# A change to a kernel

A Trainium2 kernel in raw Bass. Each change is traced through the code before it is run; then its result is given, and at the end why.

## The inputs

From the reference program:

~~~python
kernel_name = 'mk_xattn_ffn_d1_seqx_r8_828e6c'
~~~

The reference program's inputs, by name, type and shape:

~~~text
x: float32 [64, 128, 128]
ctx_768: float32 [64, 77, 96]
L0_xattn_q_w: float32 [128, 128]
L0_xattn_q_b: float32 [128]
L0_xattn_kv_w: float32 [96, 256]
L0_xattn_kv_b: float32 [256]
L0_xattn_proj_w: float32 [128, 128]
L0_xattn_proj_b: float32 [128]
L0_ffn_gamma: float32 [128]
L0_ffn_beta: float32 [128]
L0_ffn_router_w: float32 [8, 128]
L0_ffn_W1: float32 [8, 128, 512]
L0_ffn_W2: float32 [8, 512, 128]
~~~

## The kernel

This version passes the check below. Parts that the changes do not touch are left out, as marked.

~~~python
from contextlib import ExitStack
import concourse.bass as bass
from concourse import mybir
F = mybir.dt.float32
R = mybir.dt.float32r
U32 = mybir.dt.uint32
ALU = mybir.AluOpType
ACT = mybir.ActivationFunctionType
AX = mybir.AxisListType
NB, S, D = 64, 128, 128
CS, CD = 77, 96
H, HD = 16, 8
E, FF = 8, 512
# ... lines 14 to 31 stand in the diff
    def __getitem__(self, name):
        if name not in self.made:
            self.made[name] = self.ctx.enter_context(self.nc.semaphore("s_" + name))
        return self.made[name]
class Waiter:
    def __init__(self, eng, sems):
        self.eng, self.sems, self.met = eng, sems, {}
    def wait_ge(self, name, value):
        if value > self.met.get(name, 0):
            self.met[name] = value
# ... lines 42 to 64 stand in the diff
            out += [("SW", c, j)] + gap(5 if c < NC - 4 else 2)
        return out
    def table(k):
# ... lines 68 to 74 stand in the diff
    def put(step):
        if step:
            out.append(step)
            if step[:1] == ("TP",) and step[2] == 16:
                if blocks:
                    scatters.extend(("SW", step[1], j) for j in range(8))
                else:
                    tails[2] += gap(3) + rows(step[1])
            if step[:1] == ("TP",) and step[2] == 13 and step[1] in COUNTED:
                tails[3] += counted(step[1])
# ... lines 85 to 127 stand in the diff
    results = []
    for step in expert_steps():
# ... lines 130 to 135 left out
        if step[0] == "M1":
            late = step[1] >= 10 and step[2] == 3
            for _ in range(2 if late else 1):
                if scatters:
                    put(scatters.pop(0))
                elif results and step[1] >= 2 + results[0][1]:
                    put(results.pop(0))
        if step[0] == "YT" and step[1] == NBLK - 1:
# ... lines 144 to 151 stand in the diff
        late = late or step[0] == "BT"
        if step[0] in BANKED:
            k = 2 if late else n % 3
            uses[step] = (k, taken[k])
# ... lines 156 to 161 stand in the diff
def expert_steps():
    out = [("BX", 0), ("BW1", 0), ("BW2", 0), ("BX", 1), ("BW1", 1), ("BW2", 1), ("BX", 2), ("BW1", 2), ("BW2", 2), ("BT", 0)]
# ... lines 164 to 201 left out
def xattn_moe(nc, x, ctx_in, qw, qb, kw, kb, vw, vb, pw, pb, gam, bet, rwT, W1, W2, ident, sel, one24, iota, cst, tok, spare, out):
    st = ExitStack()
    with st:
        sems = Sems(nc, st)
        def tile(ctx, name, shape, dt=F, n=1):
            ts = [ctx.enter_context(nc.sbuf_tensor(f"{name}_{i}" if n > 1 else name, shape, dt)) for i in range(n)]
            return ts[0] if n == 1 else ts
# ... lines 209 to 222 left out
        idf = tile(st, "idf", [128, 128])
# ... lines 224 to 228 left out
        xh = tile(st, "xh", [128, 4, 128], F, 2)
        xTf = tile(st, "xTf", [128, TC])
        x1 = tile(st, "x1", [128, 4, 128], F, 3)
# ... lines 232 to 235 left out
        rs = tile(st, "rs", [128, 3, 4], F, 2)
        ve = tile(st, "ve", [128, 3, 4], F, 2)
        ng = tile(st, "ng", [128, 2, 4], F, 2)
# ... lines 239 to 255 left out
        near, mid = tile(st, "near", [128, 8]), tile(st, "mid", [128, 8])
# ... lines 257 to 274 left out
        sa = ExitStack()
        qwf = tile(sa, "qwf", [128, 128])
        kwf = tile(sa, "kwf", [CD, 128])
        vwf = tile(sa, "vwf", [CD, 128])
# ... lines 279 to 302 stand in the diff
        cum = cum1, tile(sb, "cum2", [128, 24, 24])
        xnb = tile(sb, "xnb", [128, TC], F, 2)
        gh, gl = tile(sb, "gh", [128, TC], R, 2), tile(sb, "gl", [128, TC], R, 2)
        sf = tile(sb, "sf", [128, TC], F, 3)
        sh = tile(sb, "sh", [128, TC], R, 6)
        sl = tile(sb, "sl", [128, TC], R, 6)
        w1 = [ws[:, 0:2, :]] + [t[:, :, :] for t in tile(sb, "w1o", [128, 2, 512], R, 2)]
# ... lines 310 to 315 left out
        rr = tile(sb, "rr", [128, NC, TC])
# ... lines 317 to 323 stand in the diff
            n += step[0] == "SC"
            m += step[0] == "M1"
            scored[step], layered[step] = n, m
# ... lines 327 to 333 stand in the diff
        rows_res = res.rearrange("b n d -> (b n) d")
        def bank(*step):
            s, n = uses[step]
            return pm[s], f"pm{s}", n
        def freed(*step):
            s, n = uses[step]
            return f"pm{s}", n + 1
        qc_done = lambda c, g: freed("QG", c, g)
# ... lines 342 to 344 left out
        def _(eng):
            w = Waiter(eng, sems)
# ... lines 347 to 358 stand in the diff
                    w.wait_ge("cT", c - 2)
# ... lines 360 to 364 left out
            def XT(c):
# ... lines 366 to 368 left out
            def KD(p):
# ... lines 370 to 372 left out
                w.wait_ge("c_kd", s + 1)
# ... lines 374 to 397 stand in the diff
            def WL(e_):
# ... lines 399 to 402 left out
            def WS(e_, k):
# ... lines 404 to 415 left out
            def BX(u):
                if u not in at_row:
                    w.wait_ge("tab", 1 if u < K1 else 2)
                    top = min(u + 4, K1 if u < K1 else NBLK)
# ... lines 420 to 430 stand in the diff
            def BW1(u):
                w.wait_ge("wst", 16 * E)
# ... lines 433 to 451 stand in the diff
                load(y1[k][:, :], lines(ys[NB * S:2 * NB * S], c), f"cb{k}")
# ... lines 453 to 460 left out
            for dst, src in ((vwf[:, :], vw), (pwf[:, :], pw), (vbb[:, :], vb), (pbb[:, :], pb), (cols[:, 2:3], gam),
# ... lines 462 to 464 left out
                load(dst, src, "ld_v")
# ... lines 466 to 472 stand in the diff
            for k in range(4):
                w.wait_ge(f"so{k}", 16 * (NC // 4))
        @block.tensor
        def _(eng):
            w = Waiter(eng, sems)
            def three(dst, wh, wl, xh_, xl, name):
                eng.matmul(dst, wl, xh_, start=True, stop=False)
                eng.matmul(dst, wh, xh_, start=False, stop=False)
                eng.matmul(dst, wh, xl, start=False, stop=True).then_inc(sems[name], 1)
# ... lines 482 to 515 left out
                eng.matmul(t[:, :], selr[:, 4 + g, :], ql[:, :], start=False, stop=True).then_inc(sems["qc"], 1)
# ... lines 517 to 522 left out
                eng.matmul(t[:, 0:KC], selr[:, 12 + g, :], kl[:, :], start=False, stop=True).then_inc(sems["kc"], 1)
            def VP(c):
                w.wait_ge("ld_v", N_LDV)
                w.wait_ge(*freed("CT", c))
                t, s, n = bank("VP", c)
                w.wait_ge(s, n)
                for i in range(4):
# ... lines 530 to 581 stand in the diff
                w.wait_ge(s, n)
                for i in range(4):
                    ins = eng.transpose(t[:, i * 128:(i + 1) * 128], zz[c % 2][:, i, 0:128], idf[:, :])
                ins.then_inc(sems["zT"], 1)
            def RT(c):
# ... lines 587 to 611 left out
            def BT(u):
# ... lines 613 to 616 left out
                for q in range(4):
                    ins = eng.transpose(pm[1][:, q * 128:(q + 1) * 128], xb[u % 3][:, q, 0:128], idf[:, :])
                ins.then_inc(sems["bT"], 1)
            def M1(u, f):
                k = 4 * u + f
                w.wait_ge(f"w1{u % 3}", 16 * (u // 3 + 1))
# ... lines 623 to 636 stand in the diff
                fs = slice(f * 128, (f + 1) * 128)
                eng.matmul(t[:, :], w2[u % 3][:, 1, fs], sh[k % 6][:, :], start=(f == 0), stop=False)
                eng.matmul(t[:, :], w2[u % 3][:, 0, fs], sh[k % 6][:, :], start=False, stop=False)
                eng.matmul(t[:, :], w2[u % 3][:, 0, fs], sl[k % 6][:, :], start=False, stop=(f == 3)).then_inc(sems["M2"], 1)
# ... lines 641 to 658 left out
        def _(eng):
# ... lines 660 to 692 left out
            def QG(c, g):
                if g % 2 == 0:
                    return
# ... lines 696 to 737 stand in the diff
                w.wait_ge("ld_v", N_LDV)
                w.wait_ge("rt", c - 1)
                eng.activation(xn[c % 2][:, :], t[:, :], ACT.Identity, bias=cols[:, 3:4],
                               scale=cols[:, 2:3]).then_inc(sems[s], 1)
            def LE(c):
                w.wait_ge(*freed("RT", c))
                eng.activation(sm[c % 2][:, 1, :, :], sm[c % 2][:, 0, :, :], ACT.Exp, scale=1.0 / TEMP).then_inc(sems["r2"], 1)
            def WS(e_, k):
                s = e_ % 2
                w.wait_ge(f"wr{s}", 32 * (e_ // 2 + 1))
# ... lines 748 to 754 stand in the diff
            def M1(u, f):
                k = 4 * u + f
# ... lines 757 to 765 stand in the diff
                w.wait_ge("yT", u)
                w.wait_ge("M2", 4 * u + 4)
                w.wait_ge("yX", u - 1)
                eng.copy(yT[u % 2][:, :], (pm[0], po)[u % 2][:, :]).then_inc(sems["yT"], 1)
# ... lines 770 to 777 stand in the diff
        @block.vector
        def _(eng):
            w = Waiter(eng, sems)
            def stats(c, k, src, *i4):
                if c >= 1:
                    w.wait_ge(f"mv{k}", 4 * c)
                for i in i4:
                    eng.bn_stats(bst[:, k, i, :], src[:, i, :]).then_inc(sems[f"bst{k}"], 1)
            def aggr(c, k):
                w.wait_ge(f"bst{k}", 4 * c + 4)
                if c >= 2:
                    w.wait_ge(f"rs{k}", c - 1)
                    w.wait_ge(f"nm_{k}", c - 1)
# ... lines 791 to 800 stand in the diff
                t, s, _ = bank("QP", c)
                w.wait_ge("qh", c + 1)
                w.wait_ge("qc", 4 * c)
                eng.scalar_tensor_tensor(ql[:, :], t[:, :], cols[:, 0:1], qh[:, :].bitcast(F), ALU.add, ALU.subtract).then_inc(sems[s], 1)
            def KL(c):
                t, s, _ = bank("KP", c)
# ... lines 807 to 809 left out
            def QG(c, g):
                if g % 2:
                    return
# ... lines 813 to 821 stand in the diff
                w.wait_ge("v", c + 1)
# ... lines 823 to 863 stand in the diff
# ... lines 864 to 873 left out
                eng.tensor_reduce(s4[c % 2][:, 0, :], logits(c), AX.X, ALU.max).then_inc(sems["router"], 1)
# ... lines 875 to 877 left out
                                  ALU.subtract).then_inc(sems[bank("RT", c)[1]], 1)
# ... lines 879 to 883 left out
                    eng.tensor_reduce(r[:, 1, :], p[:, 1, :, :], AX.X, ALU.add).then_inc(sems["router"], 1)
                elif k == 1:
                    ready(c, "r3")
                    eng.reciprocal(r[:, 2, :], r[:, 1, :]).then_inc(sems["router"], 1)
# ... lines 888 to 890 left out
                                      ALU.mult).then_inc(sems["router"], 1)
# ... lines 892 to 894 left out
                        eng.max(m8[b][:, i, :], p[:, 2, i, :]).then_inc(sems["router"], 1)
# ... lines 896 to 898 left out
                        eng.max_index(i8[b][:, i, :], m8[b][:, i, :], p[:, 2, i, :]).then_inc(sems["router"], 1)
                elif k == 7:
                    ready(c, "r7")
                    eng.tensor_copy(if8[b][:, :, :], i8[b][:, :, :]).then_inc(sems["router"], 1)
# ... lines 903 to 907 left out
                                      ALU.is_equal).then_inc(sems["router"], 1)
# ... lines 909 to 911 left out
                    eng.tensor_tensor(msk[:, 2:6, :], oh[b][:, 0, :, :], oh[b][:, 1, :, :], ALU.add).then_inc(sems["router"], 1)
# ... lines 913 to 918 left out
                    eng.tensor_tensor(msum[:, 2:6, :], msk[:, 2:6, :], msk[:, 1:5, :], ALU.add).then_inc(sems["router"], 1)
# ... lines 920 to 922 left out
                                             ALU.add).then_inc(sems["router"], 1)
# ... lines 924 to 929 left out
                    eng.tensor_scalar(tokf[(c + 1) % 2][:, :], tokf[b][:, :], float(TC), None, ALU.add).then_inc(sems["router"], 1)
# ... lines 931 to 946 left out
                                      ALU.mult).then_inc(sems["router"], 1)
# ... lines 948 to 950 left out
                                      ALU.add).then_inc(sems["router"], 1)
# ... lines 952 to 972 left out
            def TA(k, j):
# ... lines 974 to 976 left out
                step = lambda ins: ins.then_inc(sems["ta"], 1)
# ... lines 978 to 984 stand in the diff
                        step(eng.tensor_scalar(line[1][:, 1:2], p512[:, :], float(K1 * BLK), None, ALU.add))
# ... lines 986 to 1026 left out
            def TE(k):
                t, s, _ = bank("TM", k)
# ... lines 1029 to 1032 left out
                eng.tensor_copy(ebi[:, lo:hi], v[:, :, 1]).then_inc(sems["tab"], 1)
# ... lines 1034 to 1040 stand in the diff
                eng.tensor_tensor(w8[:, :, :, :], xb[u % 3][:, :, 128:144].rearrange("p q (a e) -> p q a e", a=2),
                                  tab[:, u, 2:10].unsqueeze(1).unsqueeze(1).to_broadcast([128, 4, 2, 8]), ALU.mult).then_inc(sems["w8"], 1)
                w.wait_ge("xnb", u + 1)
                w.wait_ge("M1", 4 * (u - 1))
                eng.tensor_copy(gh[s][:, :], xnb[s][:, :]).then_inc(sems["gh"], 1)
                w.wait_ge("gh", u + 1)
                eng.tensor_tensor(gl[s][:, :], xnb[s][:, :], gh[s][:, :].bitcast(F), ALU.subtract).then_inc(sems["gl"], 1)
# ... lines 1048 to 1076 left out
            def YA(c):
# ... lines 1078 to 1081 left out
                w.wait_ge("rr", 16 * NC)
                eng.tensor_tensor(y0[k][:, :], y1[k][:, :], rr[:, c, :], ALU.add).then_inc(sems["yr"], 1)
# ... lines 1084 to 1090 stand in the diff
            eng.memset(msum[:, 0:2, :], 0.0).then_inc(sems["c_v"], 1)
            eng.memset(mcum[:, 0, :], 0.0).then_inc(sems["c_v"], 1)
            for i in range(2):
                eng.memset(past[i][:, 0:1], 1.0).then_inc(sems["c_v"], 1)
                eng.memset(upto[i][:, 0:1], 0.0).then_inc(sems["c_v"], 1)
            eng.memset(past[1][:, 25:26], 0.0).then_inc(sems["c_v"], 1)
            eng.memset(span[0][:, 0:8], 0.0).then_inc(sems["c_v"], 1)
            w.wait_ge("ld_v", N_LDV)
            eng.tensor_scalar(tsum[0][:, :], eoff[:, :], 1.0 / 128, None, ALU.mult).then_inc(sems["tsum"], 1)
            stages = {"A0": A0, "A1": A1, "A2": A2, "QL": QL, "KL": KL,
# ... lines 1101 to 1106 left out
        def _(eng):
# ... lines 1108 to 1114 stand in the diff
                                      ALU.mult).then_inc(sems[name], 1)
            def A2(c):
# ... lines 1117 to 1120 left out
                eng.tensor_scalar(ng[b][:, 0, :], mv[b][:, 0, :, 0], -1.0, None, ALU.mult).then_inc(sems["nm_0"], 1)
                w.wait_ge("ve0", c + 1)
                eng.tensor_tensor(rs[b][:, 0, :], ve[b][:, 0, :], nhalf[:, 0, :], ALU.pow).then_inc(sems["rs0"], 1)
# ... lines 1124 to 1137 stand in the diff
                w.wait_ge("zz", 4 * (c - 1))
                w.wait_ge("xr", 4 * (c - 1))
                eng.tensor_scalar(ve[b][:, 1, :], mv[b][:, 1, :, 1], EPS, None, ALU.add).then_inc(sems["ve1"], 1)
# ... lines 1141 to 1217 left out
def kernel(**inputs):
# ... lines 1219 to 1238 left out
    for name, a in args:
        a = np.ascontiguousarray(a)
        arrays[f"in_{name}"] = a
        aps.append(nc.dram_tensor(f"in_{name}", a.shape, mybir.dt.from_np(a.dtype), kind="ExternalInput").ap())
# ... lines 1243 to 1246 left out
~~~

## The check

Each version is built for the chip and then run in the instruction-level simulator with its race detector on. The run must end, and the outputs must be finite and agree with the reference within bounds. A version can fail by a data race, a semaphore race, a deadlock, NaN or inf, wrong values, a read of memory that it has not written, or a refusal by the build. The simulator fills memory that was never written with NaN and refuses most reads of bytes that still belong to an earlier tile. The race detector takes semaphore waits and drains, with what follows from them, as order. Queue order serves between TensorE's matmuls and transposes, except in the row-tile case below; on another engine it does not order a compute instruction's write after an earlier compute instruction's read, whatever the distance. It also counts as data races, when nothing orders them, two engines on one PSUM bank and 32-partition quadrant, reads included; two matmuls from different row tiles of one tiling mode into one bank and quadrant; and two Pool instructions in which different Q7 cores both read or both write the same 16 partitions, the cores being counted from each operand's start partition. A wait on an engine's compute instruction covers its earlier compute instructions. Most reads of SBUF or PSUM bytes last written under another tensor's name are refused, padding included.

## Change 1, to the kernel above

~~~diff
--- before.py
+++ after.py
@@ -14,18 +14,19 @@
 BLK = 512
 NBLK = (2 * NB * S + E * (BLK - 1)) // BLK
 AREA = NB * S + BLK
-K1 = 18
+K1 = 16
 NYO = 8
 ROW = 144
 NC = NB // 4
+NP = NB // 2
 TC = 4 * S
 KC = 4 * CS
 SCALE = float(HD) ** -0.5
 EPS = 1e-5
 TEMP = 1.5
-N_LDW, N_LDV, N_CV = 6 * 16, 13 * 16, 15
+N_LDW, N_LDV, N_CV = 6 * 16, 13 * 16, 21
 ONE_EPS, EPS_EPS = 1.0 + EPS, EPS * EPS
-SLOTS = "SC0 Pv2 ST0 ON SC1 Pv3 ST1 MT SC2 ST2 PR Pu0 OT SC3 ST3 Pu1"
+SLOTS = "ST0 EX00 SC00 EX01 SC01 PV SC02 SC03 OE ON ST1 EX10 SC10 EX11 SC11 OT SC12 SC13 MT PR ND"
 class Sems:
     def __init__(self, nc, ctx):
         self.nc, self.ctx, self.made = nc, ctx, {}
@@ -42,23 +43,22 @@
             self.eng.wait_ge(self.sems[name], value)
 def stage_order():
     at = lambda c, *names: [(n, c) for n in names] if 0 <= c < NC else []
-    gap = lambda n: [None] * n
-    def front(c0, i):
-        c, n = c0 + 1, c0 + 2
-        if i == 0:
-            return at(c, "CT", "XT", "XP") + [None]
-        if i == 1:
-            return at(c, "KP") + [None] + at(c, "KL", "QP") + [None] + at(c, "QL") + at(n, "LX") + [None]
-        if i == 2:
-            two = [("KG", c, 0), ("KG", c, 1), ("KG", c, 2), ("KG", c, 3), ("QG", c, 0), ("QG", c, 1)]
-            return (two if 0 <= c < NC else []) + at(n, "A0", "A1", "A2")
-        two = [("QG", c, 2), ("QG", c, 3)]
-        return (two if 0 <= c < NC else []) + at(c, "VP") + at(n, "XH")
+    gap = lambda n: [None] * int(n)
+    def front(s):
+        k, odd = divmod(s, 2)
+        if odd:
+            c = k + 1
+            kg = [("KG", c, g) for g in range(4)] + [("KD", 2 * c)] if 0 <= c < NC else []
+            qg = [("QG", c, g) for g in range(4)] if 0 <= c < NC else []
+            return at(k + 2, "XH") + kg + at(k + 2, "XP") + qg
+        c = k + 1
+        return (([("KD", 2 * k + 1)] if 0 <= k < NC else []) + at(c, "CT", "XT") + gap(1) + at(c, "KP") + gap(1) + at(c, "KL", "QP") + gap(c < NC - 1) + at(c, "QL")
+                + at(k, "VP") + at(k + 2, "A0", "A1", "A2") + at(k + 3, "LX"))
     def norms(c):
         return at(c, "B0", "B1", "B2") + gap(22) + at(c, "B3", "XR") + gap(12) + at(c, "ZT", "XS") + gap(4)
     def router(c):
-        return (at(c, "RT") + gap(3) + at(c, "LT") + gap(1) + at(c, "LS") + gap(2) + at(c, "LE") + gap(3)
-                + [("TP", c, k) for k in range(13)] + gap(1) + at(c, "RK") + gap(2) + [("TP", c, k) for k in range(13, 17)])
+        return (at(c, "RT") + gap(1) + at(c, "LT", "LS") + gap(3) + at(c, "LE") + gap(3)
+                + [("TP", c, k) for k in range(13)] + gap(1) + at(c, "RK") + gap(1) + [("TP", c, k) for k in range(13, 17)])
     def rows(c):
         out = []
         for j in range(8):
@@ -68,7 +68,7 @@
         return ([("TA", k, j) for j in range(13)] + gap(3) + [("TM", k), ("TE", k)] + [("TA", k, j) for j in range(13, 18) if k == 1])
     def counted(c):
         i = COUNTED.index(c)
-        return ([("PD",)] if c == NC - 1 else []) + [("TN", i, j) for j in range(3)] + {NC - 4: table(1), NC - 1: table(2)}.get(c, [])
+        return ([("PD",)] if c == NC - 1 else []) + [("TN", i, j) for j in range(3)] + {NC - 5: table(1), NC - 1: table(2)}.get(c, [])
     tails = [[], [], [], []]
     out, blocks = [], False
     scatters = []
@@ -85,43 +85,42 @@
     def go():
         for steps in tails:
             put(steps.pop(0) if steps else None)
-    ok = lambda b: 0 <= b < NB
-    for t in range(-8, NB + 4):
-        c0, i = divmod(t, 4)
-        if i == 1 and 0 <= c0 - 2 < NC:
-            tails[0] += norms(c0 - 2)
-        if i == 1 and 0 <= c0 - 3 < NC:
-            tails[1] += router(c0 - 3)
-        if t >= 4 and t % 6 == 4 and t // 6 < E:
-            put(("WL", t // 6))
-        if t >= 5 and t % 6 in (5, 0) and (t - 5) // 6 < E:
-            put(("WS", (t - 5) // 6, 0 if t % 6 == 5 else 1))
-        near = front(c0, i)
+    def routed(c):
+        turned = tails[0].index(("ZT", c)) if ("ZT", c) in tails[0] else -4
+        tails[1].extend(gap(max(turned + 4 - len(tails[1]), 0)) + router(c))
+    ok = lambda p: 0 <= p < NP
+    for s in range(-6, NP + 4):
+        k, odd = divmod(s, 2)
+        if odd and 0 <= k - 2 < NC - 1:
+            tails[0] += norms(k - 2)
+        if odd and 0 <= k - 3 < NC - 2:
+            routed(k - 3)
+        if s >= 2 and s % 3 == 2 and s // 3 < E:
+            put(("WL", s // 3))
+        if s >= 4 and s % 3 in (1, 2) and (s - 4) // 3 < E:
+            put(("WS", (s - 4) // 3, s % 3 - 1))
         steps = []
-        if t % 2 == 1 and ok(t + 1):
-            put(("KD", (t + 1) // 2))
-        if t % 2 == 0 and ok(t):
-            steps.append(("QD", t // 2))
-        of = {"SC": ("SC", t), "ST": ("ST", t - 2), "Pv": ("PV", t - 3), "Pu": ("PV", t - 2), "ON": ("ON", t - 4),
-              "MT": ("MT", t - 1), "PR": ("PR", t - 4), "OT": ("OT", t - 3)}
-        for s in SLOTS.split():
-            name, b = of[s[:2]]
-            if ok(b):
-                steps.append((name, b, int(s[2:])) if s[2:] else (name, b))
+        for name in SLOTS.split():
+            p = s - {"ST": 1, "EX": 1, "SC": 0, "PV": 2, "OE": 2, "OT": 2, "ON": 3, "PR": 3, "MT": 0, "ND": 0}[name[:2]]
+            if ok(p):
+                steps.append((name[:2], p, *(int(d) for d in name[2:])))
+        near = front(s)
         n = max(len(steps), 1)
         fed = 0
         for k in range(n):
             if k < len(steps):
                 put(steps[k])
+                go()
             while near and fed < len(near) * (k + 1) // n:
                 put(near[fed])
+                go()
                 fed += 1
-            go()
         for step in near[fed:]:
             put(step)
-    tails[1] += gap(max(len(tails[0]) - len(tails[1]), 0) + 3) + router(NC - 2)
+            go()
+    routed(NC - 2)
     tails[0] += norms(NC - 1)
-    tails[1] += gap(max(len(tails[0]) - len(tails[1]), 0) + 5) + router(NC - 1)
+    routed(NC - 1)
     blocks = True
     scatters += [step for step in tails[2] if step]
     tails[2] = []
@@ -144,8 +143,8 @@
             for step in results:
                 put(step)
     return out
-COUNTED = (7, 11, 12, 15)
-BANKED = ("XT", "QP", "CT", "KP", "QG", "KG", "VP", "MT", "OT", "ON", "PR", "ZT", "RT", "RK", "TM")
+COUNTED = (7, 10, 11, 15)
+BANKED = ("SC", "XT", "QP", "CT", "KP", "QG", "KG", "VP", "MT", "OT", "ON", "PR", "ZT", "RT", "RK", "TM")
 def bank_uses(order):
     uses, taken, n, late = {}, [0, 0, 0], 0, False
     for step in order:
@@ -156,6 +155,7 @@
             taken[k] += 1
             n += 1
     return uses, taken
+NX = 6
 LAG = 3
 SHARED = 10
 FIRST_SUM = 29
@@ -279,24 +279,23 @@
         pwf = tile(sa, "pwf", [128, 128])
         vbb = tile(sa, "vbb", [CS, 128])
         pbb = tile(sa, "pbb", [128, 128])
-        xin = tile(sa, "xin", [128, 4, 128], F, 4)
+        xin = tile(sa, "xin", [128, 4, 128], F, NX)
         cin = tile(sa, "cin", [CS, 4, CD], F, 3)
         cf = tile(sa, "cf", [CD, KC], F, 2)
         qh, ql = tile(sa, "qs", [128, TC], R, 2)
         kh, kl = tile(sa, "ks", [128, KC], R, 2)
         qc = tile(sa, "qc", [128, 4, 4, S], R, 2)
         kc = tile(sa, "kc", [128, 4, 4, CS], R, 2)
-        qd = tile(sa, "qd", [128, 2, 4, 4, S], R, 2)
         kd = tile(sa, "kd", [128, 2, 4, 4, CS], R, 2)
-        v9 = tile(sa, "v9", [CS, 4 * H, 9], F, 2)
-        P = tile(sa, "P", [CS, 4 * S], F, 4)
-        mx = tile(sa, "mx", [128, 16], F, 2)
-        nm = tile(sa, "nm", [16, 128], R, 2)
+        v18 = tile(sa, "v18", [CS, 2, 2, H, 18], F, 2)
+        P = tile(sa, "P", [CS, 4, 4, S], F, 4)
+        mx = tile(sa, "mx", [128, 32], F, 2)
+        nm = tile(sa, "nm", [32, 128], R, 2)
         osb = tile(sa, "osb", [128, 4, 128], F, 2)
-        rd = tile(sa, "rd", [128, 16], F, 2)
-        on = tile(sa, "on", [128, 128], F, 2)
+        rd = tile(sa, "rd", [128, 2, H], F, 2)
+        on = tile(sa, "on", [128, 2, 128], F, 2)
         wr = tile(sa, "wr", [128, 2, 512], F, 2)
-        oT = tile(sa, "oT", [128, 128], F, 2)
+        oT = tile(sa, "oT", [128, 2, 128], F, 2)
         sa.close()
         sb = ExitStack()
         xb = [xb0] + tile(sb, "xb", [128, 4, ROW], F, 2)
@@ -317,7 +316,8 @@
         y0, y1 = tile(sb, "y0", [128, TC], F, 4), tile(sb, "y1", [128, TC], F, 4)
         sb.close()
         pt = lambda name, n: [st.enter_context(nc.psum_tensor(f"{name}{i}", [128, 512], F)) for i in range(n)]
-        pm, ps, pT, po = pt("pm", 3), pt("ps", 2), pt("pt", 2), pt("po", 1)[0]
+        pm, po = pt("pm", 3), pt("po", 1)[0]
+        pT = st.enter_context(nc.psum_tensor("pt", [128, 4, 512], F))
         order = stage_order()
         scored, layered, n, m = {}, {}, 0, 0
         for step in order:
@@ -327,7 +327,7 @@
         uses, taken_a = bank_uses(order)
         before = bank_uses(order[:order.index(("BT", 0))])[1]
         flat = lambda t: t[:, :, :].rearrange("p a b -> p (a b)")
-        hid = ps + pT
+        hid = [pT[:, k, :] for k in range(4)]
         W2v = W2.rearrange("e (k p) d -> e p k d", p=128)
         lines = lambda a, c: a[TC * c:TC * (c + 1), :].rearrange("(p q) d -> p (q d)", p=128)
         rows_out = out.rearrange("b n d -> (b n) d")
@@ -347,12 +347,12 @@
             def load(dst, src, name):
                 eng.dma_start(dst, src).then_inc(sems[name], 16)
             def x_load(c):
-                load(xin[c % 4][:, :, :], x[4 * c:4 * c + 4].rearrange("b n d -> n b d"), f"lx{c % 4}")
+                load(xin[c % NX][:, :, :], x[4 * c:4 * c + 4].rearrange("b n d -> n b d"), f"lx{c % NX}")
             def c_load(c):
                 load(cin[c % 3][:, :, :], ctx_in[4 * c:4 * c + 4].rearrange("b m d -> m b d"), f"lc{c % 3}")
             def LX(c):
-                if c >= 4:
-                    w.wait_ge(*freed("PR", 4 * (c - 4) + 3))
+                if c >= NX:
+                    w.wait_ge(*freed("PR", 2 * (c - NX) + 1))
                 if c >= 1:
                     x_load(c)
                 if c >= 3:
@@ -374,24 +374,8 @@
                 if p >= 2:
                     w.wait_ge("S", 8 * (p - 1))
                 for j in range(4):
-                    load(kd[s][32 * j:32 * j + 32, :, :, j, :].rearrange("p i g m -> p (i g) m").bitcast(F),
-                         kc[c % 2][32 * j:32 * j + 32, i:i + 2, :, :].rearrange("p i g m -> p (i g) m").bitcast(F), f"kd{s}")
-            def QD(p):
-                c, i, s = p // 2, 2 * (p % 2), p % 2
-                for g in range(4):
-                    w.wait_ge(*qc_done(c, g))
-                w.wait_ge("c_qd", s + 1)
-                if p >= 2:
-                    w.wait_ge("T", 8 * (p - 1))
-                for j in range(4):
-                    load(qd[s][32 * j:32 * j + 32, :, :, j, :].rearrange("p i g m -> p (i g) m").bitcast(F),
-                         qc[c % 2][32 * j:32 * j + 32, i:i + 2, :, :].rearrange("p i g m -> p (i g) m").bitcast(F), f"qd{s}")
-            def MT(b):
-                p = b // 2
-                w.wait_ge(*freed("MT", b))
-                w.wait_ge(f"qd{p % 2}", 64 * (p // 2 + 1))
-                load(qd[p % 2][24:25, b % 2, :, :, :].rearrange("p g j n -> p (g j) n").bitcast(F), nm[b % 2][:, :].bitcast(F),
-                     f"nm{b % 2}")
+                    load(kd[s][32 * j:32 * j + 24, :, :, j, :].rearrange("p i g m -> p (i g) m").bitcast(F),
+                         kc[c % 2][32 * j:32 * j + 24, i:i + 2, :, :].rearrange("p i g m -> p (i g) m").bitcast(F), f"kd{s}")
             def XS(c):
                 w.wait_ge("xr", 4 * c + 4)
                 load(res[4 * c:4 * c + 4].rearrange("b n d -> n b d"), xr[c % 2][:, :, :], f"sx{c % 2}")
@@ -420,11 +404,11 @@
                     at_row.update(zip(range(u, top), many(offi, u, top, E * AREA + (E - 2) * BLK)))
                     at_exp.update(zip(range(u, top), many(ebi, u, top, E - 1)))
                     for s in range(2):
-                        w.wait_ge(f"sw{s}", 128 * ((NC - 2 - s) // 2 if u < K1 else NC // 2))
+                        w.wait_ge(f"sw{s}", 128 * ((NC - 3 - s) // 2 if u < K1 else NC // 2))
                     if u >= K1:
                         w.wait_ge("pads", 16 * (E + 1))
                 if u == 1:
-                    w.wait_ge(*freed("PR", NB - 1))
+                    w.wait_ge(*freed("PR", NP - 1))
                 w.wait_ge("bT", u - 2)
                 w.wait_ge("w8", u - 2)
                 load(flat(xb[u % 3]), xs[bass.ds(at_row[u], BLK), :].rearrange("(p q) w -> p (q w)", p=128), f"xb{u % 3}")
@@ -433,19 +417,19 @@
                 w.wait_ge("wlo", 2 * E)
                 w.wait_ge("M1", 4 * (u - 2))
                 if u == 1:
-                    w.wait_ge(*freed("PR", NB - 1))
+                    w.wait_ge(*freed("PR", NP - 1))
                 load(w1[u % 3].bitcast(F), wsd[bass.ds(at_exp[u], 1), 0:2].rearrange("e a p w -> p (e a) w"), f"w1{u % 3}")
             def BW2(u):
                 w.wait_ge("M2", 4 * (u - 2))
                 load(w2[u % 3].bitcast(F), wsd[bass.ds(at_exp[u], 1), 2:4].rearrange("e a p w -> p (e a) w"), f"w2{u % 3}")
             def RL(c):
-                w.wait_ge(*freed("PR", NB - 1))
+                w.wait_ge(*freed("PR", NP - 1))
                 w.wait_ge(f"sx{c % 2}", 16 * (c // 2 + 1))
                 load(rr[:, c, :], lines(rows_res, c), "rr")
             def YL(c):
                 k = c % 4
                 w.wait_ge(f"so{k}", 16 * (c // 4))
-                last = K1 + 7 if c < 8 else K1 + 12 if c < 12 else NBLK - 1
+                last = K1 + 7 if c < 8 else K1 + 14 if c < 11 else NBLK - 1
                 for s in range(NYO):
                     w.wait_ge(f"ys{s}", 64 * ((last - s) // NYO + 1))
                 load(y0[k][:, :], lines(ys[0:NB * S], c), f"cb{k}")
@@ -466,7 +450,7 @@
             load(tokf[0][:, :], tok, "ld_t")
             load(xs[E * AREA:, :].rearrange("(p q) w -> p (q w)", q=4), spare[BLK:, :].rearrange("(p q) w -> p (q w)", q=4), "pads")
             w.wait_ge("ld_t", 16)
-            stages = {"LX": LX, "XT": XT, "KD": KD, "QD": QD, "MT": MT, "XS": XS, "WL": WL, "WS": WS, "PD": PD, "BX": BX, "BW1": BW1, "BW2": BW2, "RL": RL, "YL": YL}
+            stages = {"LX": LX, "XT": XT, "KD": KD, "XS": XS, "WL": WL, "WS": WS, "PD": PD, "BX": BX, "BW1": BW1, "BW2": BW2, "RL": RL, "YL": YL}
             for name, *at in order:
                 if name in stages:
                     stages[name](*at)
@@ -530,52 +514,62 @@
                     ins = eng.matmul(t[0:CS, i * 128:(i + 1) * 128], cf[c % 2][:, i * CS:(i + 1) * CS], vwf[:, :],
                                      start=True, stop=True)
                 ins.then_inc(sems["v"], 1)
-            def SC(b, g):
-                c, i, p, k = b // 4, b % 4, b // 2, 4 * b + g
+            def SC(p, i, g):
+                c, n_ = p // 2, 2 * (p % 2) + i
                 w.wait_ge(*qc_done(c, g))
                 w.wait_ge(f"kd{p % 2}", 64 * (p // 2 + 1))
-                w.wait_ge("mx", k - 1)
-                eng.matmul(ps[k % 2][:, 0:KC], qc[c % 2][:, i, g, :], kd[p % 2][:, b % 2, g, :, :], start=True,
+                t, s, n = bank("SC", p, i, g)
+                w.wait_ge(s, n)
+                eng.matmul(t[:, 0:KC], qc[c % 2][:, n_, g, :], kd[p % 2][:, i, g, :, :], start=True,
                            stop=True).then_inc(sems["S"], 1)
-            def MT(b):
-                w.wait_ge("mx", 4 * b + 4)
-                t, s, n = bank("MT", b)
-                w.wait_ge(s, n)
-                eng.transpose(t[0:16, 0:128], mx[b % 2][:, :], idf[:, :]).then_inc(sems["mT"], 1)
-            def ST(b, g):
-                c, i, p, k = b // 4, b % 4, b // 2, 4 * b + g
-                w.wait_ge(f"nm{b % 2}", 16 * (b // 2 + 1))
-                w.wait_ge("p", k - 1)
-                eng.matmul(pT[k % 2][0:CS, :], kc[c % 2][:, i, g, :], qd[p % 2][:, b % 2, g, :, :], start=True,
-                           stop=True).then_inc(sems["T"], 1)
-            def PV(b, g):
-                c, i, k = b // 4, b % 4, 4 * b + g
+            def MT(p):
+                w.wait_ge(*freed("SC", p, 1, 3))
+                t, s, n = bank("MT", p)
+                w.wait_ge(s, n)
+                eng.transpose(t[0:32, 0:128], mx[p % 2][:, :], idf[:, :]).then_inc(sems["mT"], 1)
+            def ST(p, i):
+                c, n_ = p // 2, 2 * (p % 2) + i
+                w.wait_ge(f"nm{p % 2}", 64 * (p // 2 + 1))
+                w.wait_ge("p", 2 * (2 * p + i))
+                for g in range(4):
+                    for j in range(4):
+                        at_j = slice(32 * j, 32 * j + 32)
+                        ins = eng.matmul(pT[0:CS, j, g * S:(g + 1) * S], kc[c % 2][at_j, n_, g, :], qc[c % 2][at_j, n_, g, :],
+                                         start=True, stop=True)
+                ins.then_inc(sems["T"], 1)
+            def PV(p):
+                c = p // 2
                 w.wait_ge(*freed("VP", c))
                 w.wait_ge("c_v", N_CV)
-                w.wait_ge("p", k + 1)
-                if g == 0:
-                    w.wait_ge("osb", b)
-                for j in range(4):
-                    ins = eng.matmul(po[32 * j:32 * j + 9, g * 128:(g + 1) * 128], v9[c % 2][:, i * H + 4 * g + j, :],
-                                     P[k % 4][:, j * S:(j + 1) * S], start=True, stop=True)
+                w.wait_ge("p", 4 * p + 4)
+                w.wait_ge("osb", p)
+                for g in range(4):
+                    for i in range(2):
+                        for j in range(4):
+                            ins = eng.matmul(po[32 * j:32 * j + 18, g * 128:(g + 1) * 128], v18[c % 2][:, p % 2, i, 4 * g + j, :],
+                                             P[(2 * p + i) % 4][:, j, g, :], start=(i == 0), stop=(i == 1))
                 ins.then_inc(sems["Og"], 1)
-            def OT(b):
-                w.wait_ge("osb", b + 1)
-                t, s, n = bank("OT", b)
+            def OT(p):
+                w.wait_ge("osb", p + 1)
+                t, s, n = bank("OT", p)
                 w.wait_ge(s, n)
                 for g in range(4):
-                    ins = eng.transpose(t[:, g * 128:(g + 1) * 128], osb[b % 2][:, g, :], idf[:, :])
+                    ins = eng.transpose(t[:, g * 128:(g + 1) * 128], osb[p % 2][:, g, :], idf[:, :])
                 ins.then_inc(sems["oX"], 1)
-            def ON(b):
-                w.wait_ge(*freed("OT", b))
-                t, s, n = bank("ON", b)
-                w.wait_ge(s, n)
-                eng.transpose(t[:, 0:128], on[b % 2][:, :], idf[:, :]).then_inc(sems["onT"], 1)
-            def PR(b):
-                w.wait_ge(*freed("ON", b))
-                t, s, n = bank("PR", b)
-                w.wait_ge(s, n)
-                eng.matmul(t[:, 0:128], oT[b % 2][:, :], pwf[:, :], start=True, stop=True).then_inc(sems["pr"], 1)
+            def ON(p):
+                w.wait_ge(*freed("OT", p))
+                t, s, n = bank("ON", p)
+                w.wait_ge(s, n)
+                for i in range(2):
+                    ins = eng.transpose(t[:, i * 128:(i + 1) * 128], on[p % 2][:, i, :], idf[:, :])
+                ins.then_inc(sems["onT"], 1)
+            def PR(p):
+                w.wait_ge(*freed("ON", p))
+                t, s, n = bank("PR", p)
+                w.wait_ge(s, n)
+                for i in range(2):
+                    ins = eng.matmul(t[:, i * 128:(i + 1) * 128], oT[p % 2][:, i, :], pwf[:, :], start=True, stop=True)
+                ins.then_inc(sems["pr"], 1)
             def ZT(c):
                 w.wait_ge("zz", 4 * c + 4)
                 t, s, n = bank("ZT", c)
@@ -623,14 +617,14 @@
                 w.wait_ge("gl", u + 1)
                 w.wait_ge("sh", k - 3)
                 fs = slice(f * 128, (f + 1) * 128)
-                three(hid[k % 4][:, :], w1[u % 3][:, 0, fs], w1[u % 3][:, 1, fs], gh[u % 2][:, :], gl[u % 2][:, :], "M1")
+                three(hid[k % 4], w1[u % 3][:, 0, fs], w1[u % 3][:, 1, fs], gh[u % 2][:, :], gl[u % 2][:, :], "M1")
             def M2(u, f):
                 k = 4 * u + f
                 w.wait_ge(f"w2{u % 3}", 16 * (u // 3 + 1))
                 w.wait_ge("sl", k + 1)
                 if k == 0:
                     w.wait_ge("pm0", before[0])
-                    w.wait_ge("osb", NB)
+                    w.wait_ge("osb", NP)
                 if f == 0:
                     w.wait_ge("yT", u - 1)
                 t = (pm[0], po)[u % 2]
@@ -696,42 +690,43 @@
                 t, s, _ = bank("QG", c, g)
                 w.wait_ge("qc", 4 * c + g + 1)
                 if c >= 2:
-                    w.wait_ge("S", 16 * (c - 1))
-                    for p in (2 * c - 4, 2 * c - 3):
-                        w.wait_ge(f"qd{p % 2}", 64 * (p // 2 + 1))
+                    w.wait_ge("T", 4 * (c - 1))
                 eng.copy(qc[c % 2][:, :, g, :], t[:, :].rearrange("p (i n) -> p i n", i=4)).then_inc(sems[s], 1)
             def KG(c, g):
                 t, s, _ = bank("KG", c, g)
                 w.wait_ge("kc", 4 * c + g + 1)
                 if c >= 2:
-                    w.wait_ge("T", 16 * (c - 1))
-                    for p in (2 * c - 4, 2 * c - 3):
-                        w.wait_ge(f"kd{p % 2}", 64 * (p // 2 + 1))
+                    w.wait_ge("T", 4 * (c - 1))
                 eng.activation(kc[c % 2][:, :, g, :], t[:, 0:KC].rearrange("p (i n) -> p i n", i=4), ACT.Identity,
                                bias=cols[:, 4:5]).then_inc(sems[s], 1)
-            def MT(b):
-                t, s, _ = bank("MT", b)
-                w.wait_ge("mT", b + 1)
-                if b >= 2:
-                    w.wait_ge(f"nm{b % 2}", 16 * (b // 2))
-                eng.copy(nm[b % 2][:, :], t[0:16, 0:128]).then_inc(sems[s], 1)
-            def ST(b, g):
-                k = 4 * b + g
-                w.wait_ge("T", k + 1)
-                w.wait_ge("Og", k - 3)
-                eng.activation(P[k % 4][:, :], pT[k % 2][0:CS, :], ACT.Exp, scale=SCALE).then_inc(sems["p"], 1)
-            def PV(b, g):
-                if g < 3:
-                    return
-                w.wait_ge("Og", 4 * b + 4)
-                w.wait_ge("oX", b - 1)
+            def MT(p):
+                t, s, _ = bank("MT", p)
+                w.wait_ge("mT", p + 1)
+                if p >= 2:
+                    w.wait_ge(f"nm{p % 2}", 64 * (p // 2))
+                eng.copy(nm[p % 2][:, :], t[0:32, 0:128]).then_inc(sems[s], 1)
+            def ND(p):
+                c, i = p // 2, 2 * (p % 2)
+                w.wait_ge(*freed("MT", p))
+                for j in range(4):
+                    eng.dma_start(qc[c % 2][32 * j + 24:32 * j + 25, i:i + 2, :, :].rearrange("p i g n -> p (i g) n").bitcast(F),
+                                  nm[p % 2][8 * j:8 * j + 8, :].bitcast(F)).then_inc(sems[f"nm{p % 2}"], 16)
+            def EX(p, i, h):
+                w.wait_ge("T", 2 * p + i + 1)
+                w.wait_ge("Og", p - 1)
+                two = slice(2 * h, 2 * h + 2)
+                eng.activation(P[(2 * p + i) % 4][:, two, :, :], pT[0:CS, two, :].rearrange("m j (g n) -> m j g n", g=4), ACT.Exp,
+                               scale=SCALE).then_inc(sems["p"], 1)
+            def OE(p):
+                w.wait_ge("Og", p + 1)
+                w.wait_ge("oX", p - 1)
                 w.wait_ge("c_v", N_CV)
-                eng.copy(osb[b % 2][:, :, :], po[:, :]).then_inc(sems["osb"], 1)
-            def ON(b):
-                t, s, _ = bank("ON", b)
-                w.wait_ge("onT", b + 1)
-                w.wait_ge("pr", b - 1)
-                eng.copy(oT[b % 2][:, :], t[:, 0:128]).then_inc(sems[s], 1)
+                eng.copy(osb[p % 2][:, :, :], po[:, :]).then_inc(sems["osb"], 1)
+            def ON(p):
+                t, s, _ = bank("ON", p)
+                w.wait_ge("onT", p + 1)
+                w.wait_ge("pr", p - 1)
+                eng.copy(oT[p % 2][:, :, :], t[:, 0:256].rearrange("p (i d) -> p i d", i=2)).then_inc(sems[s], 1)
             def ZT(c):
                 t, s, _ = bank("ZT", c)
                 w.wait_ge("zT", c + 1)
@@ -748,7 +743,7 @@
                 w.wait_ge("wst", 16 * e_)
                 eng.copy(ws[:, 2 * k, :], wr[s][:, k, :]).then_inc(sems["whi"], 1)
             def BT(u):
-                w.wait_ge(*freed("PR", NB - 1))
+                w.wait_ge(*freed("PR", NP - 1))
                 w.wait_ge("bT", u + 1)
                 w.wait_ge("gl", u - 1)
                 eng.activation(xnb[u % 2][:, :], pm[1][:, :], ACT.Identity, bias=cols[:, 3:4], scale=cols[:, 2:3]).then_inc(sems["xnb"], 1)
@@ -757,9 +752,9 @@
                 t = hid[k % 4]
                 w.wait_ge("M1", k + 1)
                 w.wait_ge("sl", k - 2)
-                eng.activation(sf[k % 3][:, :], t[:, :], ACT.Silu).then_inc(sems["sf"], 1)
+                eng.activation(sf[k % 3][:, :], t, ACT.Silu).then_inc(sems["sf"], 1)
                 w.wait_ge("M2", k - 5)
-                eng.activation(sh[k % 6][:, :], t[:, :], ACT.Silu).then_inc(sems["sh"], 1)
+                eng.activation(sh[k % 6][:, :], t, ACT.Silu).then_inc(sems["sh"], 1)
             def YC(u):
                 if SHARED <= u < FIRST_SUM:
                     return
@@ -770,8 +765,8 @@
             def YS(c):
                 w.wait_ge("yr", c + 1)
                 eng.dma_start(lines(rows_out, c), y0[c % 4][:, :]).then_inc(sems[f"so{c % 4}"], 16)
-            stages = {"XT": XT, "QP": QP, "CT": CT, "KP": KP, "QG": QG, "KG": KG, "MT": MT, "ST": ST, "PV": PV, "ON": ON, "ZT": ZT,
-                      "LE": LE, "WS": WS, "BT": BT, "M1": M1, "YC": YC, "YS": YS}
+            stages = {"XT": XT, "QP": QP, "CT": CT, "KP": KP, "QG": QG, "KG": KG, "MT": MT, "ND": ND, "EX": EX, "OE": OE, "ON": ON,
+                      "ZT": ZT, "LE": LE, "WS": WS, "BT": BT, "M1": M1, "YC": YC, "YS": YS}
             for name, *at in order:
                 if name in stages:
                     stages[name](*at)
@@ -791,10 +786,10 @@
                 for i in range(4):
                     eng.bn_aggr(mv[c % 2][:, k, i, :], bst[:, k, i, :]).then_inc(sems[f"mv{k}"], 1)
             def A0(c):
-                w.wait_ge(f"lx{c % 4}", 16 * (c // 4 + 1))
-                stats(c, 0, xin[c % 4], 0, 1)
+                w.wait_ge(f"lx{c % NX}", 16 * (c // NX + 1))
+                stats(c, 0, xin[c % NX], 0, 1)
             def A1(c):
-                stats(c, 0, xin[c % 4], 2, 3)
+                stats(c, 0, xin[c % NX], 2, 3)
             def A2(c):
                 aggr(c, 0)
             def QL(c):
@@ -813,9 +808,7 @@
                 t, s, _ = bank("QG", c, g)
                 w.wait_ge("qc", 4 * c + g + 1)
                 if c >= 2:
-                    w.wait_ge("S", 16 * (c - 1))
-                    for p in (2 * c - 4, 2 * c - 3):
-                        w.wait_ge(f"qd{p % 2}", 64 * (p // 2 + 1))
+                    w.wait_ge("T", 4 * (c - 1))
                 eng.tensor_copy(qc[c % 2][:, :, g, :], t[:, :].rearrange("p (i n) -> p i n", i=4)).then_inc(sems[s], 1)
             def VP(c):
                 t, s, _ = bank("VP", c)
@@ -823,41 +816,40 @@
                 w.wait_ge("ld_v", N_LDV)
                 w.wait_ge("c_v", N_CV)
                 if c >= 2:
-                    w.wait_ge("Og", 16 * (c - 1))
-                for i in range(4):
-                    ins = eng.tensor_tensor(v9[c % 2][:, i * H:(i + 1) * H, 0:8],
-                                            t[0:CS, i * 128:(i + 1) * 128].rearrange("p (h d) -> p h d", h=H),
-                                            vbb[:, :].rearrange("p (h d) -> p h d", h=H), ALU.add)
-                    if i == 3:
-                        ins.then_inc(sems[s], 1)
-            def SC(b, g):
-                k = 4 * b + g
-                w.wait_ge("S", k + 1)
-                w.wait_ge("mT", b - 1)
-                eng.tensor_reduce(mx[b % 2][:, 4 * g:4 * g + 4], ps[k % 2][:, 0:KC].rearrange("p (j m) -> p j m", j=4),
-                                  AX.X, ALU.max, negate=True).then_inc(sems["mx"], 1)
-            def OT(b):
-                t, s, _ = bank("OT", b)
-                v = t[:, :].rearrange("p (h r) -> p h r", r=32)
-                w.wait_ge("oX", b + 1)
-                if b >= 2:
-                    w.wait_ge(*freed("OT", b - 2))
-                eng.reciprocal(rd[b % 2][:, :], v[:, :, 8]).then_inc(sems["rd"], 1)
-                w.wait_ge("rd", b + 1)
-                w.wait_ge("onT", b - 1)
-                eng.tensor_tensor(on[b % 2][:, :].rearrange("p (h d) -> p h d", d=8), v[:, :, 0:8],
-                                  rd[b % 2][:, :].unsqueeze(2).to_broadcast([128, 16, 8]), ALU.mult).then_inc(sems[s], 1)
-            def PR(b):
-                c, i = b // 4, b % 4
-                t, s, _ = bank("PR", b)
-                w.wait_ge("pr", b + 1)
+                    w.wait_ge("Og", 2 * (c - 1))
+                v = t[0:CS, :].rearrange("p (u i h d) -> p u i h d", u=2, i=2, h=H)
+                b = vbb[:, :].rearrange("p (h d) -> p h d", h=H).unsqueeze(1).to_broadcast([CS, 2, H, 8])
+                eng.tensor_tensor(v18[c % 2][:, :, 0, :, 0:8], v[:, :, 0, :, :], b, ALU.add)
+                eng.tensor_tensor(v18[c % 2][:, :, 1, :, 9:17], v[:, :, 1, :, :], b, ALU.add).then_inc(sems[s], 1)
+            def SC(p, i, g):
+                t, s, _ = bank("SC", p, i, g)
+                w.wait_ge("S", 8 * p + 4 * i + g + 1)
+                w.wait_ge("mT", p - 1)
+                eng.tensor_reduce(mx[p % 2][:, 4 * i + g:32:8], t[:, 0:KC].rearrange("p (j m) -> p j m", j=4),
+                                  AX.X, ALU.max, negate=True).then_inc(sems[s], 1)
+            def OT(p):
+                t, s, _ = bank("OT", p)
+                v = t[:, :].rearrange("p (h r) -> p h r", r=32)[:, :, 0:18].rearrange("p h (i r) -> p i h r", i=2)
+                w.wait_ge("oX", p + 1)
+                if p >= 2:
+                    w.wait_ge(*freed("OT", p - 2))
+                eng.reciprocal(rd[p % 2][:, :, :], v[:, :, :, 8]).then_inc(sems["rd"], 1)
+                w.wait_ge("rd", p + 1)
+                w.wait_ge("onT", p - 1)
+                eng.tensor_tensor(on[p % 2][:, :, :].rearrange("p i (h d) -> p i h d", d=8), v[:, :, :, 0:8],
+                                  rd[p % 2][:, :, :].unsqueeze(3).to_broadcast([128, 2, H, 8]), ALU.mult).then_inc(sems[s], 1)
+            def PR(p):
+                c, i = p // 2, 2 * (p % 2)
+                t, s, _ = bank("PR", p)
+                w.wait_ge("pr", p + 1)
                 w.wait_ge("xp", 4 * c + 4)
                 if c >= 3:
                     w.wait_ge("xr", 4 * (c - 2))
-                eng.tensor_tensor(x1[c % 3][:, i, :], t[:, 0:128], xin[c % 4][:, i, :], ALU.add).then_inc(sems[s], 1)
+                eng.tensor_tensor(x1[c % 3][:, i:i + 2, :], t[:, 0:256].rearrange("p (i d) -> p i d", i=2), xin[c % NX][:, i:i + 2, :],
+                                  ALU.add).then_inc(sems[s], 1)
             def B0(c):
-                for b in range(4 * c, 4 * c + 4):
-                    w.wait_ge(*freed("PR", b))
+                for p in (2 * c, 2 * c + 1):
+                    w.wait_ge(*freed("PR", p))
                 stats(c, 1, x1[c % 3], 0, 1)
             def B1(c):
                 stats(c, 1, x1[c % 3], 2, 3)
@@ -978,7 +970,7 @@
                 if j == 0:
                     w.wait_ge("tn", 9 if k == 1 else 12)
                     if k == 2:
-                        w.wait_ge(*freed("PR", NB - 1))
+                        w.wait_ge(*freed("PR", NP - 1))
                     if k == 1:
                         step(eng.tensor_tensor(span[0][:, 8:16], near[:, :], span[0][:, 16:24], ALU.min))
                     else:
@@ -1034,7 +1026,7 @@
                 eng.tensor_copy(tab[:, lo:hi, :], v).then_inc(sems[s], 1)
             def BT(u):
                 s = u % 2
-                w.wait_ge(*freed("PR", NB - 1))
+                w.wait_ge(*freed("PR", NP - 1))
                 w.wait_ge(f"xb{u % 3}", 16 * (u // 3 + 1))
                 w.wait_ge(*freed("TM", 1 if u < K1 else 2))
                 w.wait_ge("w4", u)
@@ -1084,7 +1076,10 @@
             eng.memset(po[:, :], 0.0).then_inc(sems["c_v"], 1)
             eng.memset(nhalf[:, :, :], -0.5).then_inc(sems["c_v"], 1)
             for i in range(2):
-                eng.memset(v9[i][:, :, :], 1.0).then_inc(sems["c_v"], 1)
+                eng.memset(v18[i][:, :, 0, :, 8], 1.0).then_inc(sems["c_v"], 1)
+                eng.memset(v18[i][:, :, 0, :, 9:18], 0.0).then_inc(sems["c_v"], 1)
+                eng.memset(v18[i][:, :, 1, :, 0:9], 0.0).then_inc(sems["c_v"], 1)
+                eng.memset(v18[i][:, :, 1, :, 17], 1.0).then_inc(sems["c_v"], 1)
                 eng.memset(osb[i][:, :, :], 0.0).then_inc(sems["c_v"], 1)
             eng.memset(ones[:, :], 1.0).then_inc(sems["c_v"], 1)
             eng.memset(msk[:, 0:2, :], 0.0).then_inc(sems["c_v"], 1)
@@ -1108,7 +1103,6 @@
             w = Waiter(eng, sems)
             def clear(i):
                 eng.memset(kd[i][:, :, :, :, :].bitcast(F), 0.0).then_inc(sems["c_kd"], 1)
-                eng.memset(qd[i][:, :, :, :, :].bitcast(F), 0.0).then_inc(sems["c_qd"], 1)
             def apply(c, dst, src, shift, factor, name):
                 for i in range(4):
                     eng.tensor_scalar(dst[:, i, :], src[:, i, :], shift[:, i:i + 1], factor[:, i:i + 1], ALU.add,
@@ -1124,14 +1118,14 @@
             def XH(c):
                 w.wait_ge("xT", c - 1)
                 w.wait_ge("rs0", c + 1)
-                apply(c, xh[c % 2], xin[c % 4], ng[c % 2][:, 0, :], rs[c % 2][:, 0, :], "xh")
+                apply(c, xh[c % 2], xin[c % NX], ng[c % 2][:, 0, :], rs[c % 2][:, 0, :], "xh")
                 if c == 0:
                     clear(1)
             def XP(c):
                 w.wait_ge("ld_v", N_LDV)
                 w.wait_ge("xh", 4 * c + 4)
                 for i in range(4):
-                    eng.tensor_tensor(xin[c % 4][:, i, :], xin[c % 4][:, i, :], pbb[:, :], ALU.add).then_inc(sems["xp"], 1)
+                    eng.tensor_tensor(xin[c % NX][:, i, :], xin[c % NX][:, i, :], pbb[:, :], ALU.add).then_inc(sems["xp"], 1)
             def B2(c):
                 b = c % 2
                 w.wait_ge("mv1", 4 * c + 4)
~~~

### Trace

1. Hunks, in order.
- Constants: K1 18→16, NP=32, N_CV 15→21, new SLOTS.
- Order: `front(s)` per pair, `go()` after every put of a slot or `front` step, `routed`; WL/WS every 3 s; COUNTED (7,10,11,15); table(1) at chunk 11; "SC" banked; NX=6.
- SBUF: xin 6 slots, qd gone, v18, P 8 KiB ×4, mx/nm 32 wide, rd/on/oT for two batches.
- PSUM: ps and pT become one 4-bank pT.
- Sync: QD and MT gone, KD copies 24 rows, sw counts, YL limits.
- Tensor, ACT, DVE: attention per pair p; new ND and EX/OE; units of T, Og, p, osb, oX, onT, pr change.
- Pool: qd clears gone.

2. PSUM space: pm 3 + po 1 + pT 4 = 8 banks, which fits exactly. SBUF in sa: qd frees 2×16 KiB. P adds 24 KiB, xin 4, v18 about 4.5, on/oT 2, small tiles under 0.5. Net growth is near 3 KiB. The total cannot be formed, because several allocations and the sb size are left out.

3. ST: does it break the row-tile rule? `pT[0:CS, j, g*S:...]` takes kc and qc at partitions 32j..32j+31. Row tile j writes only bank j, and the Trainium skill's PSUM page forbids different row tiles in one bank. Four tiles use four banks, each output is 77 partitions × 128 columns, and starts 0/32/64/96 are legal. The increment sits on the last matmul (j=3, g=3). The check counts a wait on it as covering the earlier ones, so EX may read banks 0 and 1.

4. pT reuse: ST waits `"p", 2*(2*p+i)`. EX gives 2 per (p,i), so ST(0,1) waits 2, ST(5,0) waits 20, ST(31,1) waits 126; each means every earlier EX. EX waits `T` 2p+i+1. P slot (2p+i)%4 last served pair p-2, and EX waits Og p-1, meaning PV(0..p-2). M1 reuses the banks after gl, which follows xnb and BT's PR NP-1 wait.

5. mx and nm: SC writes `4*i+g:32:8`, four columns; the last start, 7, gives 7, 15, 23, 31. Row 8j+4i+g of the transpose suits `nm[8j:8j+8]` against `(i g)`. MT waits freed SC(p,1,3), whose DVE increment covers the other seven. SC waits mT p-1 before reusing mx. nm gains 64 per pair: ST(p) waits 64*(p//2+1), and ACT's MT(p) waits 64*(p//2) before overwriting. So a later ND cannot feed an earlier wait.

6. ND writes row 32j+24 of qc, still an operand of SC. Can SC(p) race? ND waits freed MT(p), after SC(p). SC of the other pair uses other columns. Does the row then enter the scores? KD now copies only 32j..32j+24 exclusive and Pool zeroed kd, so that kd row is zero. Whether kc holds 1 in row 32j+24 for every j depends on `cols[:, 4:5]`, whose filling is left out. The shift cancels between numerator and denominator in any case, barring overflow.

7. Removed QD/qd waits: QG and KG now wait T 4(c-1), all ST of chunk c-2. ST needs nm, nm needs MT, MT needs SC, SC needs kd at 64. So SC's qc reads and KD's kc reads are covered transitively. KD itself still waits S 8(p-1).

8. PV: in quadrant j of po, group (g,j) runs start at i=0 and accumulates at i=1. `first_mm` clears the whole bank × quadrant, but the next g begins only after i=1. So no open partial sum is lost. Data rows 18..31 stay zero from the po memset. v18 for i=0 is V,1,zeros and for i=1 is zeros,V,1, so rows 0..8 and 9..17 separate; OT's `[:, :, 0:18]`, r=9, reads denominators at 8 and 17.

9. N_CV: the printed memsets total 22 (po, nhalf, ten in the loop, ones, msk, msum, mcum, four past/upto, past[1], span) against 21. The old count was 16 against 15, and only the last, span, falls outside. The v18, osb and po memsets all precede. VP waits Og 2(c-1), through pair 2c-3, before writing v18[c%2].

10. Order, for deadlock. s=-6: LX(0); -4: LX(1), A(0); -3: XH(0), XP(0), clear(1); -2: CT(0)..QL(0); -1: KG, KD(0), QG(0); 0: SC(0). Middle: QG/KG(c) at s=2c-1 need ST(2c-3,1), placed at 2c-2. KD(2c+1) at 2c precedes SC(2c+1). VP(c) at 2c precedes PV(2c) at 2c+2. LX(c) at 2c-6 needs PR(2c-11), placed at 2c-8. EX(p) at p+1 precedes PV(p) at p+2. OE, OT, ON, PR follow. Last: PR(31) at s=34. Every such wait names an earlier step.

11. Tails: norms(c) enters at 2c+5, after PR(2c+1) at 2c+4. XR(c-3) enters at 2c-1 and is out before PR(2c) at 2c+3. In the sparse end s=31..35, few `go()` calls run, but `routed` finds ZT's index and pads by 4. ZT(c) needs rt c-1, that is RT(c-2), still emitted earlier.

12. SC in pm: `bank` and `freed` come from the same `uses`, and DVE increments once per SC, so the rotation remains counted.

13. Counts: chunks 0..11 give sw 6 and 6, which `(13-s)//2` yields. Twelve chunks make 24 blocks' worth; (12288-4088)/512 is above 16, so K1=16 full blocks exist. Table 1 waits tn 9, three COUNTED entries. YL for c<8 waits 23, and for 8..10 waits 30 as before. For c=11 the wait grows from 30 to NBLK-1=39. If the unseen expert_steps emits YL(11) before the last block loads, Sync would block itself. The placement is left out, so this stays open.

14. xin: lx{c%6}, 16*(c//6+1), with reload after PR 2(c-6)+1. XP and PR use the same modulus. The rd, on, oT and osb waits (freed OT p-2, onT p-1, pr p-1, oX p-1) suit two slots.

15. No printed line yields a fault. The riskiest new access is ND's write into live qc, closed by `w.wait_ge(*freed("MT", p))` with MT's wait on SC(p,1,3), and by kd's zero row. The main remaining doubt is YL(11)'s unseen place, which would be a deadlock. The forecast is a pass.

Verdict before the run: it passes the check (chance of passing: 72 in 100).

### Result

The version passed the check.

## Why change 1 passed

A near version deadlocked:

~~~text
DeadlockException: Deadlock detected!
simulate(): machine quiescent with 14 timeline(s) still parked — deadlock:
  Core 0: SP waits for DVE, DVE waits for SP.
  Core 0: SP is stuck at I-415 (TensorLoad, kernel.py:392): s_tab (Sem132) is 0 and must be >= 1. DVE I-12281 (TensorCopy, kernel.py:1025) would add 1, but comes 30 instructions after I-12233, where DVE is stuck; 1 more instruction would add to it.
  Core 0: DVE is stuck at I-12233 (EventSemaphore, just before kernel.py:1033): s_xb0 (Sem135) is 0 and must be >= 16. SP I-491
~~~

From that version to this one:

~~~diff
--- before.py
+++ after.py
@@ -15,5 +15,5 @@
 NBLK = (2 * NB * S + E * (BLK - 1)) // BLK
 AREA = NB * S + BLK
-K1 = 18
+K1 = 16
 NYO = 8
 ROW = 144
@@ -69,5 +69,5 @@
     def counted(c):
         i = COUNTED.index(c)
-        return ([("PD",)] if c == NC - 1 else []) + [("TN", i, j) for j in range(3)] + {NC - 4: table(1), NC - 1: table(2)}.get(c, [])
+        return ([("PD",)] if c == NC - 1 else []) + [("TN", i, j) for j in range(3)] + {NC - 5: table(1), NC - 1: table(2)}.get(c, [])
     tails = [[], [], [], []]
     out, blocks = [], False
@@ -144,5 +144,5 @@
                 put(step)
     return out
-COUNTED = (7, 11, 12, 15)
+COUNTED = (7, 10, 11, 15)
 BANKED = ("SC", "XT", "QP", "CT", "KP", "QG", "KG", "VP", "MT", "OT", "ON", "PR", "ZT", "RT", "RK", "TM")
 def bank_uses(order):
@@ -405,5 +405,5 @@
                     at_exp.update(zip(range(u, top), many(ebi, u, top, E - 1)))
                     for s in range(2):
-                        w.wait_ge(f"sw{s}", 128 * ((NC - 2 - s) // 2 if u < K1 else NC // 2))
+                        w.wait_ge(f"sw{s}", 128 * ((NC - 3 - s) // 2 if u < K1 else NC // 2))
                     if u >= K1:
                         w.wait_ge("pads", 16 * (E + 1))
@@ -430,5 +430,5 @@
                 k = c % 4
                 w.wait_ge(f"so{k}", 16 * (c // 4))
-                last = K1 + 7 if c < 8 else K1 + 12 if c < 12 else NBLK - 1
+                last = K1 + 7 if c < 8 else K1 + 14 if c < 11 else NBLK - 1
                 for s in range(NYO):
                     w.wait_ge(f"ys{s}", 64 * ((last - s) // NYO + 1))
~~~

DVE and Sync each run in order. `BX(0)` on Sync waits `w.wait_ge("tab", 1 if u < K1 else 2)`, and only `TE(1)` on DVE raises `tab` to 1. `BT(0)` on DVE waits for the block that `BX(0)` loads. So `TE(1)` must precede `BT(0)` in the emitted order. That rule comes from the code and the message.

`TE(1)` belongs to `table(1)`, which `counted(c)` queues only when step 13 of a counted chunk's router is put. The near version hung it on chunk 12 (`NC - 4`). There DVE is stuck with `s_xb0` at 0, and the copy that would raise `s_tab` comes 30 instructions later. Sync is stuck on `s_tab`. The likely reason is that chunk 12's router now ends too late in the stretched order; the exact step counts are not printed.

This version hangs the table on chunk 11: `NC - 5: table(1)` with `COUNTED = (7, 10, 11, 15)`. The other numbers follow. Three counted chunks still give `tn` 9. The `sw` wait asks for 6 and 6 chunks. Twelve chunks hold 12288 rows, and (12288 - 4088) / 512 is 16.02, so `K1 = 16` full blocks are certain; 13 chunks gave 18.02.

On a chip. No chip run of this version is shown, and a pass in the simulator leaves that open.

The trace in hindsight. The forecast was right, but no step tested the order that most nearly failed: `TE(1)` before `BT(0)`. Step 13 came closest; its `tn`, `sw` and K1 counts are right, and they keep the earlier table sound. One figure there is false: "the wait grows from 30 to NBLK-1=39". NBLK is 20472 // 512 = 39, so NBLK-1 is 38. Its doubt about `YL(11)` rested on left-out lines; the pass settles it for the simulator. Step 15's "main remaining doubt" therefore named the wrong deadlock. Step 10's claim that "Every such wait names an earlier step" covers the attention waits it lists and leaves out `tab`. Steps 2 and 6 rested partly on left-out lines, the space total and the filling of `cols`; the pass settles the first for this check, but not the second, since the shift cancels in any case, barring overflow.

To carry over. When a reschedule delays the routing steps, check that the step which raises a table's semaphore is still emitted before the first step on its own engine that waits for a load needing that table. If the table moves to an earlier chunk, recount the blocks and scatters that chunk guarantees.
